# A change to a kernel

A Trainium2 kernel in raw Bass. Each change is traced through the code before it is run; then its result is given, and at the end why.

## The inputs

The reference program's inputs, by name, type and shape:

~~~text
r_user_features: int32 [512, 1]
r_candidate_features: int32 [512, 1]
r_recent_features: int32 [512, 50]
L0_rec_user_emb: float32 [12500, 128]
L0_rec_cand_emb: float32 [2500, 128]
L0_rec_recent_emb: float32 [50, 2500, 128]
L0_rec_gru_W_ih: float32 [384, 128]
L0_rec_gru_W_hh: float32 [384, 128]
L0_rec_gru_b_ih: float32 [384]
L0_rec_gru_b_hh: float32 [384]
L0_rec_att_W1: float32 [512, 32]
L0_rec_att_b1: float32 [32]
L0_rec_att_a1: float32 []
L0_rec_att_W2: float32 [32, 32]
L0_rec_att_b2: float32 [32]
L0_rec_att_a2: float32 []
L0_rec_att_W3: float32 [32, 1]
L0_rec_att_b3: float32 [1]
L0_rec_aug_Wr: float32 [256, 128]
L0_rec_aug_br: float32 [128]
L0_rec_aug_Wu: float32 [256, 128]
L0_rec_aug_bu: float32 [128]
L0_rec_aug_Wh: float32 [256, 128]
L0_rec_aug_bh: float32 [128]
L0_rec_dnn_W1: float32 [384, 128]
L0_rec_dnn_b1: float32 [128]
L0_rec_bn1_g: float32 [128]
L0_rec_bn1_b: float32 [128]
L0_rec_dnn_a1: float32 []
L0_rec_dnn_W2: float32 [128, 64]
L0_rec_dnn_b2: float32 [64]
L0_rec_bn2_g: float32 [64]
L0_rec_bn2_b: float32 [64]
L0_rec_dnn_a2: float32 []
L0_rec_dnn_W3: float32 [64, 1]
L0_rec_dnn_b3: float32 [1]
~~~

## The kernel

This version passes the check below.

~~~python
import concourse.bass as bass
from concourse import mybir
from contextlib import ExitStack
B = 512
P = 128
NC = B // P
T = 50
CANDS = 2500
USERS = 12500
H2 = 64
A = 32
G = P // A
LAG = 5
FIRST = LAG + 1
RING = 8
AHEAD = 4
LOOPS = (T - FIRST - AHEAD) // RING
EPS = 1e-5
(IH_R, IH_Z, IH_N, HH_R, HH_Z, HH_N, AUG_R, AUG_U, AUG_H, DNN_B1, BN1_G, BN1_B, ATT_B1, ATT_B2,
 DNN_B2, BN2_G, BN2_B, ATT_A1, ATT_A2, DNN_A1, DNN_A2, ATT_B3, DNN_B3, SMALL) = range(24)
(W_IR, W_IZ, W_IN, W_HR, W_HZ, W_HN, W_ARX, W_AUX, W_AHX, W_ARH, W_AUH, W_AHH,
 W_DU, W_DC, W_DH, WEIGHTS) = range(16)
SPLIT = W_AUH + 1
def recommender(nc, recent_idx, user_idx, cand_idx, user_emb, cand_emb, recent_emb,
                weights, small, att_w1, att_w2, att_w3, dnn_w2, dnn_w3, out):
    fp32 = mybir.dt.float32
    fp32r = mybir.dt.float32r
    i32 = mybir.dt.int32
    ALU = mybir.AluOpType
    ACT = mybir.ActivationFunctionType
    with ExitStack() as ctx:
        def sb(name, shape, dt=fp32):
            return ctx.enter_context(nc.sbuf_tensor(name, shape, dt))
        def sem(name):
            return ctx.enter_context(nc.semaphore(name))
        w = sb("w", [P, WEIGHTS, P])
        w_hi = sb("w_hi", [P, SPLIT, P], fp32r)
        w_lo = sb("w_lo", [P, SPLIT, P], fp32r)
        sm = sb("sm", [P, SMALL])
        bias_r = sb("bias_r", [P, 1])
        bias_z = sb("bias_z", [P, 1])
        att_nb2 = sb("att_nb2", [P, 1])
        att_na2 = sb("att_na2", [P, 1])
        w1 = sb("w1", [P, 4, A])
        w1_hs = sb("w1_hs", [P, A])
        w1_c = sb("w1_c", [P, G, A])
        w2_diag = sb("w2_diag", [P, P])
        w3_diag = sb("w3_diag", [P, G])
        d2 = sb("d2", [P, H2])
        d3 = sb("d3", [H2, 1])
        identity = sb("identity", [P, P])
        idx_raw = sb("idx_raw", [P, T + 2, NC], i32)
        idx_off = sb("idx_off", [P, T + 2, NC], i32)
        idx_neg = sb("idx_neg", [P, T + 2, NC])
        idx_flt = sb("idx_flt", [P, T + 2, NC])
        idx_all = sb("idx_all", [P, T + 2, NC], i32)
        idx_now = sb("idx_now", [P, 2, AHEAD, NC], i32)
        fix_raw = sb("fix_raw", [P, 2, NC], i32)
        fix_neg = sb("fix_neg", [P, 2, NC])
        fix_flt = sb("fix_flt", [P, 2, NC])
        fix_idx = sb("fix_idx", [P, 2, NC], i32)
        rows = sb("rows", [P, RING, NC, P])
        fix_rows = sb("fix_rows", [P, 2, NC, P])
        x_hi = sb("x_hi", [P, 2, B], fp32r)
        x_lo = sb("x_lo", [P, 2, B], fp32r)
        user_t = sb("user_t", [P, B])
        cand_t = sb("cand_t", [P, B])
        h = sb("h", [P, RING, B])
        h_hi = sb("h_hi", [P, RING, B], fp32r)
        h_lo = sb("h_lo", [P, RING, B], fp32r)
        r = sb("r", [P, B])
        z = sb("z", [P, B])
        rhn = sb("rhn", [P, B])
        n_pre = sb("n_pre", [P, B])
        n = sb("n", [P, B])
        zh = sb("zh", [P, B])
        zn = sb("zn", [P, B])
        hc = sb("hc", [P, G, B])
        att_c = sb("att_c", [P, B])
        att_v1 = sb("att_v1", [P, B])
        att_n1 = sb("att_n1", [P, B])
        att_o1 = sb("att_o1", [P, B])
        att_p2 = sb("att_p2", [P, B])
        att_n2 = sb("att_n2", [P, B])
        att_o2 = sb("att_o2", [P, B])
        score = sb("score", [G, B])
        score_all = sb("score_all", [P, 2, G, B])
        score_dram = nc.dram_tensor("score_dram", [G, B], fp32, kind="Internal").ap()
        ah = sb("ah", [P, 2, B])
        ah_hi = sb("ah_hi", [P, B], fp32r)
        ah_lo = sb("ah_lo", [P, B], fp32r)
        ar = sb("ar", [P, B])
        au = sb("au", [P, B])
        su = sb("su", [P, B])
        rh = sb("rh", [P, B])
        hhat = sb("hhat", [P, B])
        keep = sb("keep", [P, B])
        take = sb("take", [P, B])
        dx = sb("dx", [P, B])
        dy = sb("dy", [P, B])
        dn = sb("dn", [P, B])
        dz1 = sb("dz1", [P, B])
        dz2 = sb("dz2", [H2, B])
        stats = sb("stats", [P, 6])
        aggr = sb("aggr", [P, 2])
        var_eps = sb("var_eps", [P, 1])
        std = sb("std", [P, 1])
        rstd = sb("rstd", [P, 1])
        gain = sb("gain", [P, 1])
        mgain = sb("mgain", [P, 1])
        shift = sb("shift", [P, 1])
        y = sb("y", [1, B])
        def bank(name):
            return ctx.enter_context(nc.psum_tensor(name, [P, B], fp32))
        ps_r, ps_z, ps_nx, ps_nh = bank("ps_r"), bank("ps_z"), bank("ps_nx"), bank("ps_nh")
        ps_x, ps_att, ps_au = bank("ps_x"), bank("ps_att"), bank("ps_au")
        ps_a = bank("ps_a")
        idx_loaded, small_loaded, w_loaded, att_loaded, dnn_loaded = map(
            sem, ("idx_loaded", "small_loaded", "w_loaded", "att_loaded", "dnn_loaded"))
        diag_cleared, identity_step, offsets_made = map(sem, ("diag_cleared", "identity_step", "offsets_made"))
        idx_step, idx_ready, idx_copied = map(sem, ("idx_step", "idx_ready", "idx_copied"))
        gathered = [sem(f"gathered{s}") for s in range(RING)]
        fix_gathered = sem("fix_gathered")
        setup_step, w_ready, states_zeroed = map(sem, ("setup_step", "w_ready", "states_zeroed"))
        fix_turned, fix_copied, cand_done, att_c_ready = map(
            sem, ("fix_turned", "fix_copied", "cand_done", "att_c_ready"))
        x_turned, x_hi_ready, x_lo_ready = map(sem, ("x_turned", "x_hi_ready", "x_lo_ready"))
        nx_done, r_done, nh_done, z_done = map(sem, ("nx_done", "r_done", "nh_done", "z_done"))
        r_ready, z_ready, n_ready = map(sem, ("r_ready", "z_ready", "n_ready"))
        rhn_ready, n_pre_ready, zh_ready, zn_ready = map(sem, ("rhn_ready", "n_pre_ready", "zh_ready", "zn_ready"))
        h_ready, h_hi_ready, h_lo_ready, hc_ready = map(sem, ("h_ready", "h_hi_ready", "h_lo_ready", "hc_ready"))
        att1_done, att2_done, att3_done = map(sem, ("att1_done", "att2_done", "att3_done"))
        v1_ready, n1_ready, o1_ready, p2_ready, n2_ready, o2_ready = map(
            sem, ("v1_ready", "n1_ready", "o1_ready", "p2_ready", "n2_ready", "o2_ready"))
        score_ready, score_stored = map(sem, ("score_ready", "score_stored"))
        spread = [sem(f"spread{j}") for j in range(G)]
        ar_done, au_done, ah_done = map(sem, ("ar_done", "au_done", "ah_done"))
        ar_ready, au_ready, hhat_ready = map(sem, ("ar_ready", "au_ready", "hhat_ready"))
        rh_ready, su_ready, keep_ready, take_ready, ah_ready, ah_hi_ready, ah_lo_ready = map(
            sem, ("rh_ready", "su_ready", "keep_ready", "take_ready", "ah_ready", "ah_hi_ready", "ah_lo_ready"))
        dnn1_done, dnn2_done, dnn3_done, dnn_step, var_ready, std_ready, y_ready, stored = map(
            sem, ("dnn1_done", "dnn2_done", "dnn3_done", "dnn_step", "var_ready", "std_ready", "y_ready", "stored"))
        def col(c, parts=P):
            return sm[0:parts, c:c + 1]
        def exists(i, k):
            return 0 <= RING * i + k < T if isinstance(i, int) else True
        def count(eng, semaphore, value):
            if not isinstance(value, int) or value > 0:
                eng.wait_ge(semaphore, value)
        def ends_group(i, k):
            return exists(i, k) and (k % G == G - 1 or (isinstance(i, int) and RING * i + k == T - 1))
        def group(i, k):
            return (RING // G) * i + k // G
        def run(eng, step):
            for k in range(FIRST):
                step(0, k)
            with eng.Fori(0, LOOPS) as i:
                for k in range(FIRST, FIRST + RING):
                    step(i, k)
            for k in range(FIRST, T + LAG + 1 - RING * LOOPS):
                step(LOOPS, k)
        block = ctx.enter_context(nc.Block())
        @block.sync
        def _(sp):
            sp.dma_start(idx_raw[:, 0:T, :], recent_idx).then_inc(idx_loaded, 16)
            sp.dma_start(fix_raw[:, 0, :], user_idx).then_inc(idx_loaded, 16)
            sp.dma_start(fix_raw[:, 1, :], cand_idx).then_inc(idx_loaded, 16)
            sp.dma_start(w[:, 0:SPLIT, :], weights[:, 0:SPLIT, :]).then_inc(w_loaded, 16)
            sp.dma_start(sm[:], small).then_inc(small_loaded, 16)
            sp.dma_start(w[:, SPLIT:WEIGHTS, :], weights[:, SPLIT:WEIGHTS, :]).then_inc(w_loaded, 16)
            sp.dma_start(w1[:], att_w1).then_inc(att_loaded, 16)
            sp.dma_start(d2[:], dnn_w2).then_inc(dnn_loaded, 16)
            sp.dma_start(d3[:], dnn_w3).then_inc(dnn_loaded, 16)
            sp.wait_ge(diag_cleared, 2)
            for j in range(G):
                block_j = slice(A * j, A * (j + 1))
                sp.dma_start(w2_diag[block_j, block_j], att_w2).then_inc(att_loaded, 16)
                sp.dma_start(w3_diag[block_j, j:j + 1], att_w3).then_inc(att_loaded, 16)
            for g in range(-(-T // G)):
                sp.wait_ge(score_ready, g + 1)
                for j in range(G):
                    count(sp, spread[j], 16 * g)
                sp.dma_start(score_dram, score[:]).then_inc(score_stored, 16)
                sp.wait_ge(score_stored, 16 * g + 16)
                count(sp, su_ready, G * g - G)
                for j in range(min(G, T - G * g)):
                    sp.dma_start(score_all[:, g % 2, j, :], score_dram[j:j + 1, :].broadcast_to([P, B]))\
                        .then_inc(spread[j], 16)
            sp.wait_ge(y_ready, 1)
            sp.dma_start(out, y[:]).then_inc(stored, 16)
            sp.wait_ge(stored, 16)
        @block.gpsimd
        def _(pool):
            nc.gpsimd.iota(idx_off[:], pattern=[[CANDS, T + 2], [0, NC]], base=0,
                           channel_multiplier=0).then_inc(offsets_made, 1)
            nc.gpsimd.memset(identity[:], 0.0).then_inc(identity_step, 1)
            pool.wait_ge(identity_step, 1)
            nc.gpsimd.affine_select(out=identity[:], in_=identity[:], compare_op=ALU.not_equal, fill=1.0,
                                    base=0, pattern=[[-1, P]], channel_multiplier=1).then_inc(identity_step, 1)
            def place_indices(i, k):
                half = (k // AHEAD) % 2
                if not (isinstance(i, int) and RING * i + k < 2 * AHEAD):
                    last = k - AHEAD - 1
                    pool.wait_ge(gathered[last % RING], 16 * NC * (i + last // RING + 1))
                nc.gpsimd.tensor_copy(idx_now[:, half], idx_all[:, bass.ds(RING * i + k, AHEAD), :])\
                    .then_inc(idx_copied, 1)
            def gather(i, k, chunks=range(NC)):
                for c in chunks:
                    nc.gpsimd.indirect_dma_start(
                        rows[:, k % RING, c, :], None, recent_emb,
                        bass.IndirectOffsetOnAxis(ap=idx_now[:, (k // AHEAD) % 2, k % AHEAD, c:c + 1], axis=0))\
                        .then_inc(gathered[k % RING], 16)
            pool.wait_ge(idx_ready, 1)
            place_indices(0, 0)
            place_indices(0, AHEAD)
            pool.wait_ge(idx_copied, 2)
            gather(0, 0)
            for f, table in enumerate((user_emb, cand_emb)):
                for c in range(NC):
                    nc.gpsimd.indirect_dma_start(
                        fix_rows[:, f, c, :], None, table,
                        bass.IndirectOffsetOnAxis(ap=fix_idx[:, f, c:c + 1], axis=0)).then_inc(fix_gathered, 16)
            for k in range(1, AHEAD):
                gather(0, k)
            def step(i, k):
                t = RING * i + k
                if exists(i, k + AHEAD):
                    gather(i, k + AHEAD, (0, 1))
                if (k + 1) % AHEAD == 0 and exists(i, k + 1 + AHEAD):
                    place_indices(i, k + 1 + AHEAD)
                    pool.wait_ge(idx_copied, (RING // AHEAD) * i + (k + 1) // AHEAD + 2)
                if exists(i, k):
                    pool.wait_ge(z_ready, t + 1)
                    count(pool, h_ready, t)
                    nc.gpsimd.tensor_tensor(zh[:], z[:], h[:, (k - 1) % RING, :], ALU.mult).then_inc(zh_ready, 1)
                if exists(i, k + AHEAD):
                    gather(i, k + AHEAD, (2,))
                if exists(i, k):
                    pool.wait_ge(h_ready, t + 1)
                    nc.gpsimd.tensor_tensor(hc[:, k % G, :], h[:, k % RING, :], cand_t[:], ALU.mult)\
                        .then_inc(hc_ready, 1)
                if exists(i, k - LAG):
                    s = t - LAG
                    pool.wait_ge(spread[(k - LAG) % G], 16 * group(i, k - LAG) + 16)
                    pool.wait_ge(au_ready, s + 1)
                    nc.gpsimd.tensor_tensor(su[:], au[:], score_all[:, ((k - LAG) // G) % 2, (k - LAG) % G, :],
                                            ALU.mult).then_inc(su_ready, 1)
                if exists(i, k + AHEAD):
                    gather(i, k + AHEAD, (3,))
            pool.wait_ge(fix_copied, 2)
            pool.wait_ge(states_zeroed, 6)
            run(pool, step)
        @block.scalar
        def _(act):
            def split_x(i, k):
                act.wait_ge(x_turned, RING * i + k + 1)
                nc.scalar.activation(x_hi[:, k % 2, :], ps_x[:], ACT.Copy).then_inc(x_hi_ready, 1)
            for f, dst in enumerate((user_t, cand_t)):
                act.wait_ge(fix_turned, f + 1)
                nc.scalar.activation(dst[:], ps_x[:], ACT.Copy).then_inc(fix_copied, 1)
            split_x(0, 0)
            split_x(0, 1)
            def step(i, k):
                t = RING * i + k
                s = t - LAG
                gru, aug = exists(i, k), exists(i, k - LAG)
                if ends_group(i, k - 2):
                    g = group(i, k - 2)
                    act.wait_ge(att3_done, g + 1)
                    count(act, score_stored, 16 * g)
                    nc.scalar.activation(score[:], ps_att[0:G, :], ACT.Sigmoid, bias=col(ATT_B3, G))\
                        .then_inc(score_ready, 1)
                if gru:
                    act.wait_ge(r_done, t + 1)
                    nc.scalar.activation(r[:], ps_r[:], ACT.Sigmoid, bias=bias_r[:]).then_inc(r_ready, 1)
                    act.wait_ge(z_done, t + 1)
                    nc.scalar.activation(z[:], ps_z[:], ACT.Sigmoid, bias=bias_z[:]).then_inc(z_ready, 1)
                if exists(i, k + 2):
                    split_x(i, k + 2)
                if gru:
                    act.wait_ge(n_pre_ready, t + 1)
                    nc.scalar.activation(n[:], n_pre[:], ACT.Tanh, bias=col(IH_N)).then_inc(n_ready, 1)
                if aug:
                    act.wait_ge(ar_done, s + 1)
                    nc.scalar.activation(ar[:], ps_a[:], ACT.Sigmoid, bias=col(AUG_R)).then_inc(ar_ready, 1)
                    act.wait_ge(au_done, s + 1)
                    nc.scalar.activation(au[:], ps_au[:], ACT.Sigmoid, bias=col(AUG_U)).then_inc(au_ready, 1)
                if gru:
                    act.wait_ge(h_ready, t + 1)
                    nc.scalar.activation(h_hi[:, k % RING, :], h[:, k % RING, :], ACT.Copy).then_inc(h_hi_ready, 1)
                if ends_group(i, k - 1):
                    act.wait_ge(att2_done, group(i, k - 1) + 1)
                    nc.scalar.activation(att_p2[:], ps_att[:], ACT.Relu, bias=col(ATT_B2)).then_inc(p2_ready, 1)
                    nc.scalar.activation(att_n2[:], ps_att[:], ACT.Relu, bias=att_nb2[:], scale=-1.0).then_inc(n2_ready, 1)
                if aug:
                    act.wait_ge(ah_done, s + 1)
                    nc.scalar.activation(hhat[:], ps_a[:], ACT.Tanh, bias=col(AUG_H)).then_inc(hhat_ready, 1)
            run(act, step)
            for layer, parts in ((0, P), (1, H2)):
                act.wait_ge(var_ready, layer + 1)
                nc.scalar.activation(std[0:parts], var_eps[0:parts], ACT.Sqrt).then_inc(std_ready, 1)
        @block.vector
        def _(dve):
            nc.vector.memset(w2_diag[:], 0.0).then_inc(diag_cleared, 1)
            nc.vector.memset(w3_diag[:], 0.0).then_inc(diag_cleared, 1)
            for state in (h, h_hi, h_lo):
                last = state[:, RING - 1, :]
                nc.vector.memset(last.bitcast(fp32) if state is not h else last, 0.0).then_inc(states_zeroed, 1)
            nc.vector.memset(ah[:, 1, :], 0.0).then_inc(states_zeroed, 1)
            for state in (ah_hi, ah_lo):
                nc.vector.memset(state[:].bitcast(fp32), 0.0).then_inc(states_zeroed, 1)
            nc.vector.memset(idx_all[:], 0).then_inc(idx_step, 1)
            dve.wait_ge(idx_loaded, 48)
            steps = 1
            def idx_op(ins):
                nonlocal steps
                steps += 1
                ins.then_inc(idx_step, 1)
                dve.wait_ge(idx_step, steps)
            idx_op(nc.vector.tensor_scalar(idx_neg[:, 0:T, :], idx_raw[:, 0:T, :], 0.0, float(CANDS), ALU.is_lt, ALU.mult))
            idx_op(nc.vector.tensor_tensor(idx_flt[:, 0:T, :], idx_raw[:, 0:T, :], idx_neg[:, 0:T, :], ALU.add))
            idx_op(nc.vector.tensor_scalar(idx_flt[:, 0:T, :], idx_flt[:, 0:T, :], 0.0, float(CANDS - 1), ALU.max, ALU.min))
            for f, size in enumerate((USERS, CANDS)):
                idx_op(nc.vector.tensor_scalar(fix_neg[:, f, :], fix_raw[:, f, :], 0.0, float(size), ALU.is_lt, ALU.mult))
                idx_op(nc.vector.tensor_tensor(fix_flt[:, f, :], fix_raw[:, f, :], fix_neg[:, f, :], ALU.add))
                idx_op(nc.vector.tensor_scalar(fix_idx[:, f, :], fix_flt[:, f, :], 0.0, float(size - 1), ALU.max, ALU.min))
            dve.wait_ge(offsets_made, 1)
            nc.vector.tensor_tensor(idx_all[:, 0:T, :], idx_flt[:, 0:T, :], idx_off[:, 0:T, :], ALU.add)\
                .then_inc(idx_ready, 1)
            dve.wait_ge(w_loaded, 32)
            nc.vector.tensor_copy(w_hi[:], w[:, 0:SPLIT, :]).then_inc(setup_step, 1)
            dve.wait_ge(setup_step, 1)
            nc.vector.tensor_tensor(w_lo[:], w[:, 0:SPLIT, :], w_hi[:].bitcast(fp32), ALU.subtract).then_inc(w_ready, 1)
            dve.wait_ge(small_loaded, 16)
            nc.vector.tensor_tensor(bias_r[:], col(IH_R), col(HH_R), ALU.add).then_inc(w_ready, 1)
            nc.vector.tensor_tensor(bias_z[:], col(IH_Z), col(HH_Z), ALU.add).then_inc(w_ready, 1)
            nc.vector.tensor_scalar(att_nb2[:], col(ATT_B2), -1.0, None, ALU.mult).then_inc(w_ready, 1)
            nc.vector.tensor_scalar(att_na2[:], col(ATT_A2), -1.0, None, ALU.mult).then_inc(w_ready, 1)
            dve.wait_ge(att_loaded, 16 * (1 + 2 * G))
            nc.vector.tensor_tensor(w1_hs[:], w1[:, 0, :], w1[:, 2, :], ALU.add).then_inc(w_ready, 1)
            for j in range(G):
                nc.vector.tensor_tensor(w1_c[:, j, :], w1[:, 1, :], w1[:, 2, :], ALU.subtract).then_inc(w_ready, 1)
            dve.wait_ge(cand_done, 1)
            nc.vector.tensor_scalar(att_c[:], ps_att[:], col(ATT_B1), None, ALU.add).then_inc(att_c_ready, 1)
            def split_x(i, k):
                dve.wait_ge(x_hi_ready, RING * i + k + 1)
                nc.vector.tensor_tensor(x_lo[:, k % 2, :], ps_x[:], x_hi[:, k % 2, :].bitcast(fp32),
                                        ALU.subtract).then_inc(x_lo_ready, 1)
            split_x(0, 0)
            split_x(0, 1)
            def step(i, k):
                t = RING * i + k
                s = t - LAG
                gru, aug = exists(i, k), exists(i, k - LAG)
                slot = k % RING
                if exists(i, k - LAG - 1):
                    new = ah[:, (k - LAG - 1) % 2, :]
                    dve.wait_ge(hhat_ready, s)
                    nc.vector.tensor_tensor(take[:], su[:], hhat[:], ALU.mult).then_inc(take_ready, 1)
                    dve.wait_ge(keep_ready, s)
                    dve.wait_ge(take_ready, s)
                    nc.vector.tensor_tensor(new, take[:], keep[:], ALU.subtract).then_inc(ah_ready, 1)
                    dve.wait_ge(ah_ready, s)
                    nc.vector.tensor_copy(ah_hi[:], new).then_inc(ah_hi_ready, 1)
                    dve.wait_ge(ah_hi_ready, s)
                    nc.vector.tensor_tensor(ah_lo[:], new, ah_hi[:].bitcast(fp32), ALU.subtract).then_inc(ah_lo_ready, 1)
                if gru:
                    dve.wait_ge(nh_done, t + 1)
                    dve.wait_ge(r_ready, t + 1)
                    nc.vector.scalar_tensor_tensor(out=rhn[:], in0=ps_nh[:], scalar=col(HH_N), in1=r[:],
                                                   op0=ALU.add, op1=ALU.mult).then_inc(rhn_ready, 1)
                    dve.wait_ge(nx_done, t + 1)
                    dve.wait_ge(rhn_ready, t + 1)
                    nc.vector.tensor_tensor(n_pre[:], ps_nx[:], rhn[:], ALU.add).then_inc(n_pre_ready, 1)
                if exists(i, k + 2):
                    split_x(i, k + 2)
                if ends_group(i, k - 1):
                    g = group(i, k - 1)
                    dve.wait_ge(att1_done, g + 1)
                    nc.vector.tensor_tensor(att_v1[:], ps_att[:], att_c[:], ALU.add).then_inc(v1_ready, 1)
                    dve.wait_ge(v1_ready, g + 1)
                    nc.vector.tensor_scalar(att_n1[:], att_v1[:], 0.0, col(ATT_A1), ALU.min, ALU.mult).then_inc(n1_ready, 1)
                    dve.wait_ge(n1_ready, g + 1)
                    nc.vector.scalar_tensor_tensor(out=att_o1[:], in0=att_v1[:], scalar=0.0, in1=att_n1[:],
                                                   op0=ALU.max, op1=ALU.add).then_inc(o1_ready, 1)
                if gru:
                    dve.wait_ge(n_ready, t + 1)
                    nc.vector.scalar_tensor_tensor(out=zn[:], in0=z[:], scalar=1.0, in1=n[:],
                                                   op0=ALU.subtract, op1=ALU.mult).then_inc(zn_ready, 1)
                    dve.wait_ge(zh_ready, t + 1)
                    dve.wait_ge(zn_ready, t + 1)
                    nc.vector.tensor_tensor(h[:, slot, :], zh[:], zn[:], ALU.subtract).then_inc(h_ready, 1)
                if aug:
                    old = ah[:, (k - LAG - 1) % 2, :]
                    dve.wait_ge(ar_ready, s + 1)
                    count(dve, ah_ready, s)
                    nc.vector.tensor_tensor(rh[:], ar[:], old, ALU.mult).then_inc(rh_ready, 1)
                if gru:
                    dve.wait_ge(h_ready, t + 1)
                    dve.wait_ge(h_hi_ready, t + 1)
                    nc.vector.tensor_tensor(h_lo[:, slot, :], h[:, slot, :], h_hi[:, slot, :].bitcast(fp32),
                                            ALU.subtract).then_inc(h_lo_ready, 1)
                if aug:
                    dve.wait_ge(su_ready, s + 1)
                    nc.vector.scalar_tensor_tensor(out=keep[:], in0=su[:], scalar=1.0, in1=old,
                                                   op0=ALU.subtract, op1=ALU.mult).then_inc(keep_ready, 1)
                if ends_group(i, k - 1):
                    dve.wait_ge(p2_ready, g + 1)
                    dve.wait_ge(n2_ready, g + 1)
                    nc.vector.scalar_tensor_tensor(out=att_o2[:], in0=att_n2[:], scalar=att_na2[:], in1=att_p2[:],
                                                   op0=ALU.mult, op1=ALU.add).then_inc(o2_ready, 1)
            run(dve, step)
            done = 0
            def link(ins):
                nonlocal done
                done += 1
                ins.then_inc(dnn_step, 1)
                dve.wait_ge(dnn_step, done)
            for layer, (parts, ps, made, b, g_, b_, a, dst) in enumerate((
                    (P, ps_r, dnn1_done, DNN_B1, BN1_G, BN1_B, DNN_A1, dz1),
                    (H2, ps_z, dnn2_done, DNN_B2, BN2_G, BN2_B, DNN_A2, dz2))):
                on = slice(0, parts)
                dve.wait_ge(made, 1)
                link(nc.vector.tensor_scalar(dx[on], ps[on], col(b, parts), None, ALU.add))
                link(nc.vector.bn_stats(stats[on], dx[on]))
                link(nc.vector.bn_aggr(aggr[on], stats[on]))
                nc.vector.tensor_scalar(var_eps[on], aggr[on, 1:2], EPS, None, ALU.add).then_inc(var_ready, 1)
                dve.wait_ge(std_ready, layer + 1)
                link(nc.vector.reciprocal(rstd[on], std[on]))
                link(nc.vector.tensor_tensor(gain[on], rstd[on], col(g_, parts), ALU.mult))
                link(nc.vector.tensor_tensor(mgain[on], aggr[on, 0:1], gain[on], ALU.mult))
                link(nc.vector.tensor_tensor(shift[on], col(b_, parts), mgain[on], ALU.subtract))
                link(nc.vector.tensor_scalar(dy[on], dx[on], gain[on], shift[on], ALU.mult, ALU.add))
                link(nc.vector.tensor_scalar(dn[on], dy[on], 0.0, col(a, parts), ALU.min, ALU.mult))
                link(nc.vector.scalar_tensor_tensor(out=dst[on], in0=dy[on], scalar=0.0, in1=dn[on],
                                                    op0=ALU.max, op1=ALU.add))
            dve.wait_ge(dnn3_done, 1)
            nc.vector.tensor_scalar(y[:], ps_nx[0:1, :], col(DNN_B3, 1), None, ALU.add).then_inc(y_ready, 1)
        @block.tensor
        def _(pe):
            mm = nc.tensor.matmul
            def turn(src, semaphore):
                for c in range(NC):
                    last = nc.tensor.transpose(ps_x[:, c * P:(c + 1) * P], src[:, c, :], identity[:])
                last.then_inc(semaphore, 1)
            def turn_x(i, k):
                pe.wait_ge(gathered[k % RING], 16 * NC * (i + k // RING + 1))
                turn(rows[:, k % RING], x_turned)
            def exact(ps, block_, hi, lo, start, stop):
                mm(ps[:], w_hi[:, block_, :], hi, start=start, stop=False)
                mm(ps[:], w_lo[:, block_, :], hi, start=False, stop=False)
                return mm(ps[:], w_hi[:, block_, :], lo, start=False, stop=stop)
            def input_gate(i, k, ps, block_, read, closed):
                pe.wait_ge(x_lo_ready, RING * i + k + 1)
                count(pe, read, RING * i + k)
                return exact(ps, block_, x_hi[:, k % 2, :], x_lo[:, k % 2, :], True, closed)
            pe.wait_ge(identity_step, 2)
            pe.wait_ge(fix_gathered, 16 * 2 * NC)
            turn(fix_rows[:, 0], fix_turned)
            pe.wait_ge(fix_copied, 1)
            turn(fix_rows[:, 1], fix_turned)
            pe.wait_ge(fix_copied, 2)
            turn_x(0, 0)
            pe.wait_ge(w_ready, 6 + G)
            mm(ps_att[:], w1_c[:].rearrange("p g a -> p (g a)"), cand_t[:], start=True, stop=True).then_inc(cand_done, 1)
            pe.wait_ge(x_lo_ready, 1)
            turn_x(0, 1)
            input_gate(0, 0, ps_r, W_IR, r_ready, False)
            input_gate(0, 0, ps_nx, W_IN, n_pre_ready, True).then_inc(nx_done, 1)
            input_gate(0, 0, ps_z, W_IZ, z_ready, False)
            pe.wait_ge(states_zeroed, 6)
            def step(i, k):
                t = RING * i + k
                s = t - LAG
                gru, aug = exists(i, k), exists(i, k - LAG)
                prev = (k - 1) % RING
                if gru:
                    hi, lo = h_hi[:, prev, :], h_lo[:, prev, :]
                    count(pe, h_hi_ready, t)
                    mm(ps_r[:], w_hi[:, W_HR, :], hi, start=False, stop=False)
                    mm(ps_r[:], w_lo[:, W_HR, :], hi, start=False, stop=False)
                    count(pe, rhn_ready, t)
                    mm(ps_nh[:], w_hi[:, W_HN, :], hi, start=True, stop=False)
                    mm(ps_nh[:], w_lo[:, W_HN, :], hi, start=False, stop=False)
                    count(pe, h_lo_ready, t)
                    mm(ps_r[:], w_hi[:, W_HR, :], lo, start=False, stop=True).then_inc(r_done, 1)
                    mm(ps_nh[:], w_hi[:, W_HN, :], lo, start=False, stop=True).then_inc(nh_done, 1)
                    exact(ps_z, W_HZ, hi, lo, False, True).then_inc(z_done, 1)
                if exists(i, k + 2):
                    count(pe, x_lo_ready, t + 2)
                    turn_x(i, k + 2)
                if aug:
                    slot = (k - LAG) % RING
                    state_hi, state_lo = h_hi[:, slot, :], h_lo[:, slot, :]
                    count(pe, au_ready, s)
                    exact(ps_au, W_AUX, state_hi, state_lo, True, False)
                    count(pe, hhat_ready, s)
                    exact(ps_a, W_ARX, state_hi, state_lo, True, False)
                if exists(i, k + 1):
                    input_gate(i, k + 1, ps_r, W_IR, r_ready, False)
                if aug:
                    count(pe, ah_hi_ready, s)
                    mm(ps_a[:], w_hi[:, W_ARH, :], ah_hi[:], start=False, stop=False)
                    mm(ps_a[:], w_lo[:, W_ARH, :], ah_hi[:], start=False, stop=False)
                    count(pe, ah_lo_ready, s)
                    mm(ps_a[:], w_hi[:, W_ARH, :], ah_lo[:], start=False, stop=True).then_inc(ar_done, 1)
                    exact(ps_au, W_AUH, ah_hi[:], ah_lo[:], False, True).then_inc(au_done, 1)
                if exists(i, k + 1):
                    input_gate(i, k + 1, ps_nx, W_IN, n_pre_ready, True).then_inc(nx_done, 1)
                if ends_group(i, k - 1):
                    g = group(i, k - 1)
                    pe.wait_ge(o1_ready, g + 1)
                    mm(ps_att[:], w2_diag[:], att_o1[:], start=True, stop=True).then_inc(att2_done, 1)
                if aug:
                    pe.wait_ge(ar_ready, s + 1)
                    exact(ps_a, W_AHX, state_hi, state_lo, True, False)
                    pe.wait_ge(rh_ready, s + 1)
                    mm(ps_a[:], w[:, W_AHH, :], rh[:], start=False, stop=True).then_inc(ah_done, 1)
                if exists(i, k + 1):
                    input_gate(i, k + 1, ps_z, W_IZ, z_ready, False)
                if ends_group(i, k - 1):
                    pe.wait_ge(o2_ready, g + 1)
                    mm(ps_att[0:G, :], w3_diag[:], att_o2[:], start=True, stop=True).then_inc(att3_done, 1)
                if ends_group(i, k):
                    first = k - k % G
                    count(pe, score_ready, group(i, k))
                    pe.wait_ge(hc_ready, t + 1)
                    for j in range(G):
                        mm(ps_att[A * j:A * (j + 1), :], w1_hs[:], h[:, (first + j) % RING, :], start=True, stop=False)
                    for j in range(G):
                        last = mm(ps_att[A * j:A * (j + 1), :], w1[:, 3, :], hc[:, j, :], start=False, stop=True)
                    last.then_inc(att1_done, 1)
            run(pe, step)
            pe.wait_ge(w_loaded, 32)
            mm(ps_r[:], w[:, W_DU, :], user_t[:], start=True, stop=False)
            mm(ps_r[:], w[:, W_DC, :], cand_t[:], start=False, stop=False)
            pe.wait_ge(ah_ready, T)
            mm(ps_r[:], w[:, W_DH, :], ah[:, (T - 1) % 2, :], start=False, stop=True).then_inc(dnn1_done, 1)
            pe.wait_ge(dnn_loaded, 32)
            pe.wait_ge(dnn_step, 10)
            mm(ps_z[0:H2, :], d2[:], dz1[:], start=True, stop=True).then_inc(dnn2_done, 1)
            pe.wait_ge(dnn_step, 20)
            mm(ps_nx[0:1, :], d3[:], dz2[:], start=True, stop=True).then_inc(dnn3_done, 1)
def kernel(**inputs):
    import numpy as np
    import concourse.bacc as bacc
    from concourse.bass_utils import run_bass_kernel_spmd
    x = {name.replace("L0_rec_", ""): np.asarray(a) for name, a in inputs.items()}
    def rows_of(a, n):
        return a.reshape(n, P, a.shape[1]).transpose(1, 0, 2)
    def chunks(idx):
        return np.ascontiguousarray(idx.reshape(NC, P, -1).transpose(1, 2, 0))
    ih, hh = rows_of(x["gru_W_ih"], 3), rows_of(x["gru_W_hh"], 3)
    wr, wu, wh = (rows_of(x[k], 2) for k in ("aug_Wr", "aug_Wu", "aug_Wh"))
    dnn = rows_of(x["dnn_W1"], 3)
    weights = np.empty((P, WEIGHTS, P), np.float32)
    for block, a in ((W_IR, ih[:, 0].T), (W_IZ, ih[:, 1].T), (W_IN, ih[:, 2].T),
                     (W_HR, hh[:, 0].T), (W_HZ, hh[:, 1].T), (W_HN, hh[:, 2].T),
                     (W_ARX, wr[:, 0]), (W_ARH, wr[:, 1]), (W_AUX, wu[:, 0]), (W_AUH, wu[:, 1]),
                     (W_AHH, wh[:, 0]), (W_AHX, wh[:, 1]), (W_DU, dnn[:, 0]), (W_DC, dnn[:, 1]), (W_DH, dnn[:, 2])):
        weights[:, block] = a
    small = np.zeros((P, SMALL), np.float32)
    for c, a in ((IH_R, x["gru_b_ih"][0:P]), (IH_Z, x["gru_b_ih"][P:2 * P]), (IH_N, x["gru_b_ih"][2 * P:]),
                 (HH_R, x["gru_b_hh"][0:P]), (HH_Z, x["gru_b_hh"][P:2 * P]), (HH_N, x["gru_b_hh"][2 * P:]),
                 (AUG_R, x["aug_br"]), (AUG_U, x["aug_bu"]), (AUG_H, x["aug_bh"]),
                 (DNN_B1, x["dnn_b1"]), (BN1_G, x["bn1_g"]), (BN1_B, x["bn1_b"]),
                 (ATT_B1, np.tile(x["att_b1"], G)), (ATT_B2, np.tile(x["att_b2"], G)),
                 (DNN_B2, x["dnn_b2"]), (BN2_G, x["bn2_g"]), (BN2_B, x["bn2_b"])):
        small[0:a.shape[0], c] = a
    for c, name in ((ATT_A1, "att_a1"), (ATT_A2, "att_a2"), (DNN_A1, "dnn_a1"), (DNN_A2, "dnn_a2"),
                    (ATT_B3, "att_b3"), (DNN_B3, "dnn_b3")):
        small[:, c] = x[name].reshape(())
    arrays = {
        "recent_idx": chunks(x["r_recent_features"]),
        "user_idx": chunks(x["r_user_features"])[:, 0],
        "cand_idx": chunks(x["r_candidate_features"])[:, 0],
        "user_emb": x["user_emb"],
        "cand_emb": x["cand_emb"],
        "recent_emb": x["recent_emb"].reshape(T * CANDS, P),
        "weights": weights,
        "small": small,
        "att_w1": rows_of(x["att_W1"], 4),
        "att_w2": x["att_W2"],
        "att_w3": x["att_W3"],
        "dnn_w2": x["dnn_W2"],
        "dnn_w3": x["dnn_W3"],
    }
    arrays = {name: np.ascontiguousarray(a) for name, a in arrays.items()}
    nc = bacc.Bacc("TRN2", target_bir_lowering=False, num_devices=1)
    aps = {name: nc.dram_tensor(name, a.shape, mybir.dt.from_np(a.dtype), kind="ExternalInput").ap()
           for name, a in arrays.items()}
    out = nc.dram_tensor("out", (1, B), mybir.dt.float32, kind="ExternalOutput").ap()
    recommender(nc, **aps, out=out)
    result = run_bass_kernel_spmd(nc, [arrays], core_ids=[0])
    return result.results[0]["out"].reshape(B, 1)
~~~

## The check

Each version is built for the chip and then run in the instruction-level simulator with its race detector on. The run must end, and the outputs must be finite and agree with the reference within bounds. A version can fail by a data race, a semaphore race, a deadlock, NaN or inf, wrong values, a read of memory that it has not written, or a refusal by the build. The simulator fills memory that was never written with NaN and refuses most reads of bytes that still belong to an earlier tile.

## Change 1, to the kernel above

~~~diff
--- before.py
+++ after.py
@@ -21,6 +21,7 @@
 (W_IR, W_IZ, W_IN, W_HR, W_HZ, W_HN, W_ARX, W_AUX, W_AHX, W_ARH, W_AUH, W_AHH,
  W_DU, W_DC, W_DH, WEIGHTS) = range(16)
 SPLIT = W_AUH + 1
+INPUT = W_IN + 1
 def recommender(nc, recent_idx, user_idx, cand_idx, user_emb, cand_emb, recent_emb,
                 weights, small, att_w1, att_w2, att_w3, dnn_w2, dnn_w3, out):
     fp32 = mybir.dt.float32
@@ -115,15 +116,18 @@
         ps_r, ps_z, ps_nx, ps_nh = bank("ps_r"), bank("ps_z"), bank("ps_nx"), bank("ps_nh")
         ps_x, ps_att, ps_au = bank("ps_x"), bank("ps_att"), bank("ps_au")
         ps_a = bank("ps_a")
+        fix_idx_loaded, input_w_loaded, rest_w_loaded = map(
+            sem, ("fix_idx_loaded", "input_w_loaded", "rest_w_loaded"))
         idx_loaded, small_loaded, w_loaded, att_loaded, dnn_loaded = map(
             sem, ("idx_loaded", "small_loaded", "w_loaded", "att_loaded", "dnn_loaded"))
         diag_cleared, identity_step, offsets_made = map(sem, ("diag_cleared", "identity_step", "offsets_made"))
         idx_step, idx_ready, idx_copied = map(sem, ("idx_step", "idx_ready", "idx_copied"))
         gathered = [sem(f"gathered{s}") for s in range(RING)]
-        fix_gathered = sem("fix_gathered")
-        setup_step, w_ready, states_zeroed = map(sem, ("setup_step", "w_ready", "states_zeroed"))
-        fix_turned, fix_copied, cand_done, att_c_ready = map(
-            sem, ("fix_turned", "fix_copied", "cand_done", "att_c_ready"))
+        fix_gathered = [sem("user_gathered"), sem("cand_gathered")]
+        setup_step, w_ready, bias_ready, states_zeroed = map(
+            sem, ("setup_step", "w_ready", "bias_ready", "states_zeroed"))
+        fix_turned, fix_copied, cand_done, att_c_ready, att_w_ready = map(
+            sem, ("fix_turned", "fix_copied", "cand_done", "att_c_ready", "att_w_ready"))
         x_turned, x_hi_ready, x_lo_ready = map(sem, ("x_turned", "x_hi_ready", "x_lo_ready"))
         nx_done, r_done, nh_done, z_done = map(sem, ("nx_done", "r_done", "nh_done", "z_done"))
         r_ready, z_ready, n_ready = map(sem, ("r_ready", "z_ready", "n_ready"))
@@ -163,11 +167,12 @@
         @block.sync
         def _(sp):
             sp.dma_start(idx_raw[:, 0:T, :], recent_idx).then_inc(idx_loaded, 16)
-            sp.dma_start(fix_raw[:, 0, :], user_idx).then_inc(idx_loaded, 16)
-            sp.dma_start(fix_raw[:, 1, :], cand_idx).then_inc(idx_loaded, 16)
-            sp.dma_start(w[:, 0:SPLIT, :], weights[:, 0:SPLIT, :]).then_inc(w_loaded, 16)
+            sp.dma_start(fix_raw[:, 0, :], user_idx).then_inc(fix_idx_loaded, 16)
+            sp.dma_start(fix_raw[:, 1, :], cand_idx).then_inc(fix_idx_loaded, 16)
+            sp.dma_start(w[:, 0:INPUT, :], weights[:, 0:INPUT, :]).then_inc(input_w_loaded, 16)
+            sp.dma_start(w[:, INPUT:SPLIT, :], weights[:, INPUT:SPLIT, :]).then_inc(w_loaded, 16)
             sp.dma_start(sm[:], small).then_inc(small_loaded, 16)
-            sp.dma_start(w[:, SPLIT:WEIGHTS, :], weights[:, SPLIT:WEIGHTS, :]).then_inc(w_loaded, 16)
+            sp.dma_start(w[:, SPLIT:WEIGHTS, :], weights[:, SPLIT:WEIGHTS, :]).then_inc(rest_w_loaded, 16)
             sp.dma_start(w1[:], att_w1).then_inc(att_loaded, 16)
             sp.dma_start(d2[:], dnn_w2).then_inc(dnn_loaded, 16)
             sp.dma_start(d3[:], dnn_w3).then_inc(dnn_loaded, 16)
@@ -210,16 +215,18 @@
                         rows[:, k % RING, c, :], None, recent_emb,
                         bass.IndirectOffsetOnAxis(ap=idx_now[:, (k // AHEAD) % 2, k % AHEAD, c:c + 1], axis=0))\
                         .then_inc(gathered[k % RING], 16)
+            def gather_fixed(f, table):
+                for c in range(NC):
+                    nc.gpsimd.indirect_dma_start(
+                        fix_rows[:, f, c, :], None, table,
+                        bass.IndirectOffsetOnAxis(ap=fix_idx[:, f, c:c + 1], axis=0)).then_inc(fix_gathered[f], 16)
             pool.wait_ge(idx_ready, 1)
             place_indices(0, 0)
             place_indices(0, AHEAD)
             pool.wait_ge(idx_copied, 2)
             gather(0, 0)
-            for f, table in enumerate((user_emb, cand_emb)):
-                for c in range(NC):
-                    nc.gpsimd.indirect_dma_start(
-                        fix_rows[:, f, c, :], None, table,
-                        bass.IndirectOffsetOnAxis(ap=fix_idx[:, f, c:c + 1], axis=0)).then_inc(fix_gathered, 16)
+            pool.wait_ge(idx_ready, 2)
+            gather_fixed(1, cand_emb)
             for k in range(1, AHEAD):
                 gather(0, k)
             def step(i, k):
@@ -247,18 +254,20 @@
                                             ALU.mult).then_inc(su_ready, 1)
                 if exists(i, k + AHEAD):
                     gather(i, k + AHEAD, (3,))
-            pool.wait_ge(fix_copied, 2)
+            pool.wait_ge(fix_copied, 1)
             pool.wait_ge(states_zeroed, 6)
             run(pool, step)
+            gather_fixed(0, user_emb)
         @block.scalar
         def _(act):
             def split_x(i, k):
                 act.wait_ge(x_turned, RING * i + k + 1)
                 nc.scalar.activation(x_hi[:, k % 2, :], ps_x[:], ACT.Copy).then_inc(x_hi_ready, 1)
-            for f, dst in enumerate((user_t, cand_t)):
-                act.wait_ge(fix_turned, f + 1)
-                nc.scalar.activation(dst[:], ps_x[:], ACT.Copy).then_inc(fix_copied, 1)
             split_x(0, 0)
+            act.wait_ge(small_loaded, 16)
+            act.wait_ge(bias_ready, 4)
+            act.wait_ge(fix_turned, 1)
+            nc.scalar.activation(cand_t[:], ps_att[:], ACT.Copy).then_inc(fix_copied, 1)
             split_x(0, 1)
             def step(i, k):
                 t = RING * i + k
@@ -296,57 +305,63 @@
                     act.wait_ge(ah_done, s + 1)
                     nc.scalar.activation(hhat[:], ps_a[:], ACT.Tanh, bias=col(AUG_H)).then_inc(hhat_ready, 1)
             run(act, step)
+            act.wait_ge(fix_turned, 2)
+            nc.scalar.activation(user_t[:], ps_x[:], ACT.Copy).then_inc(fix_copied, 1)
             for layer, parts in ((0, P), (1, H2)):
                 act.wait_ge(var_ready, layer + 1)
                 nc.scalar.activation(std[0:parts], var_eps[0:parts], ACT.Sqrt).then_inc(std_ready, 1)
         @block.vector
         def _(dve):
-            nc.vector.memset(w2_diag[:], 0.0).then_inc(diag_cleared, 1)
-            nc.vector.memset(w3_diag[:], 0.0).then_inc(diag_cleared, 1)
-            for state in (h, h_hi, h_lo):
-                last = state[:, RING - 1, :]
-                nc.vector.memset(last.bitcast(fp32) if state is not h else last, 0.0).then_inc(states_zeroed, 1)
-            nc.vector.memset(ah[:, 1, :], 0.0).then_inc(states_zeroed, 1)
-            for state in (ah_hi, ah_lo):
-                nc.vector.memset(state[:].bitcast(fp32), 0.0).then_inc(states_zeroed, 1)
             nc.vector.memset(idx_all[:], 0).then_inc(idx_step, 1)
-            dve.wait_ge(idx_loaded, 48)
             steps = 1
             def idx_op(ins):
                 nonlocal steps
                 steps += 1
                 ins.then_inc(idx_step, 1)
                 dve.wait_ge(idx_step, steps)
+            dve.wait_ge(idx_loaded, 16)
             idx_op(nc.vector.tensor_scalar(idx_neg[:, 0:T, :], idx_raw[:, 0:T, :], 0.0, float(CANDS), ALU.is_lt, ALU.mult))
             idx_op(nc.vector.tensor_tensor(idx_flt[:, 0:T, :], idx_raw[:, 0:T, :], idx_neg[:, 0:T, :], ALU.add))
             idx_op(nc.vector.tensor_scalar(idx_flt[:, 0:T, :], idx_flt[:, 0:T, :], 0.0, float(CANDS - 1), ALU.max, ALU.min))
+            dve.wait_ge(offsets_made, 1)
+            nc.vector.tensor_tensor(idx_all[:, 0:T, :], idx_flt[:, 0:T, :], idx_off[:, 0:T, :], ALU.add)\
+                .then_inc(idx_ready, 1)
+            dve.wait_ge(fix_idx_loaded, 32)
             for f, size in enumerate((USERS, CANDS)):
                 idx_op(nc.vector.tensor_scalar(fix_neg[:, f, :], fix_raw[:, f, :], 0.0, float(size), ALU.is_lt, ALU.mult))
                 idx_op(nc.vector.tensor_tensor(fix_flt[:, f, :], fix_raw[:, f, :], fix_neg[:, f, :], ALU.add))
-                idx_op(nc.vector.tensor_scalar(fix_idx[:, f, :], fix_flt[:, f, :], 0.0, float(size - 1), ALU.max, ALU.min))
-            dve.wait_ge(offsets_made, 1)
-            nc.vector.tensor_tensor(idx_all[:, 0:T, :], idx_flt[:, 0:T, :], idx_off[:, 0:T, :], ALU.add)\
-                .then_inc(idx_ready, 1)
-            dve.wait_ge(w_loaded, 32)
-            nc.vector.tensor_copy(w_hi[:], w[:, 0:SPLIT, :]).then_inc(setup_step, 1)
-            dve.wait_ge(setup_step, 1)
-            nc.vector.tensor_tensor(w_lo[:], w[:, 0:SPLIT, :], w_hi[:].bitcast(fp32), ALU.subtract).then_inc(w_ready, 1)
-            dve.wait_ge(small_loaded, 16)
-            nc.vector.tensor_tensor(bias_r[:], col(IH_R), col(HH_R), ALU.add).then_inc(w_ready, 1)
-            nc.vector.tensor_tensor(bias_z[:], col(IH_Z), col(HH_Z), ALU.add).then_inc(w_ready, 1)
-            nc.vector.tensor_scalar(att_nb2[:], col(ATT_B2), -1.0, None, ALU.mult).then_inc(w_ready, 1)
-            nc.vector.tensor_scalar(att_na2[:], col(ATT_A2), -1.0, None, ALU.mult).then_inc(w_ready, 1)
-            dve.wait_ge(att_loaded, 16 * (1 + 2 * G))
-            nc.vector.tensor_tensor(w1_hs[:], w1[:, 0, :], w1[:, 2, :], ALU.add).then_inc(w_ready, 1)
-            for j in range(G):
-                nc.vector.tensor_tensor(w1_c[:, j, :], w1[:, 1, :], w1[:, 2, :], ALU.subtract).then_inc(w_ready, 1)
-            dve.wait_ge(cand_done, 1)
-            nc.vector.tensor_scalar(att_c[:], ps_att[:], col(ATT_B1), None, ALU.add).then_inc(att_c_ready, 1)
+                last = nc.vector.tensor_scalar(fix_idx[:, f, :], fix_flt[:, f, :], 0.0, float(size - 1), ALU.max, ALU.min)
+            last.then_inc(idx_ready, 1)
+            nc.vector.memset(w2_diag[:], 0.0).then_inc(diag_cleared, 1)
+            nc.vector.memset(w3_diag[:], 0.0).then_inc(diag_cleared, 1)
+            parts = (slice(0, INPUT), slice(INPUT, SPLIT))
+            for part, arrived in zip(parts, (input_w_loaded, w_loaded)):
+                dve.wait_ge(arrived, 16)
+                nc.vector.tensor_copy(w_hi[:, part, :], w[:, part, :]).then_inc(setup_step, 1)
+                dve.wait_ge(setup_step, 1 if part is parts[0] else 2)
+                nc.vector.tensor_tensor(w_lo[:, part, :], w[:, part, :], w_hi[:, part, :].bitcast(fp32),
+                                        ALU.subtract).then_inc(w_ready, 1)
+            nc.vector.memset(h[:, RING - 1, :], 0.0).then_inc(states_zeroed, 1)
+            nc.vector.memset(ah[:, 1, :], 0.0).then_inc(states_zeroed, 1)
+            for state in (h_hi[:, RING - 1, :], h_lo[:, RING - 1, :], ah_hi[:], ah_lo[:]):
+                nc.vector.memset(state.bitcast(fp32), 0.0).then_inc(states_zeroed, 1)
             def split_x(i, k):
                 dve.wait_ge(x_hi_ready, RING * i + k + 1)
                 nc.vector.tensor_tensor(x_lo[:, k % 2, :], ps_x[:], x_hi[:, k % 2, :].bitcast(fp32),
                                         ALU.subtract).then_inc(x_lo_ready, 1)
+            dve.wait_ge(small_loaded, 16)
+            nc.vector.tensor_tensor(bias_r[:], col(IH_R), col(HH_R), ALU.add).then_inc(bias_ready, 1)
+            nc.vector.tensor_tensor(bias_z[:], col(IH_Z), col(HH_Z), ALU.add).then_inc(bias_ready, 1)
+            nc.vector.tensor_scalar(att_nb2[:], col(ATT_B2), -1.0, None, ALU.mult).then_inc(bias_ready, 1)
+            nc.vector.tensor_scalar(att_na2[:], col(ATT_A2), -1.0, None, ALU.mult).then_inc(bias_ready, 1)
+            dve.wait_ge(att_loaded, 16 * (1 + 2 * G))
+            nc.vector.tensor_tensor(w1_hs[:], w1[:, 0, :], w1[:, 2, :], ALU.add)
+            for j in range(G):
+                last = nc.vector.tensor_tensor(w1_c[:, j, :], w1[:, 1, :], w1[:, 2, :], ALU.subtract)
+            last.then_inc(att_w_ready, 1)
             split_x(0, 0)
+            dve.wait_ge(cand_done, 1)
+            nc.vector.tensor_scalar(att_c[:], ps_au[:], col(ATT_B1), None, ALU.add).then_inc(att_c_ready, 1)
             split_x(0, 1)
             def step(i, k):
                 t = RING * i + k
@@ -400,15 +415,15 @@
                     dve.wait_ge(h_hi_ready, t + 1)
                     nc.vector.tensor_tensor(h_lo[:, slot, :], h[:, slot, :], h_hi[:, slot, :].bitcast(fp32),
                                             ALU.subtract).then_inc(h_lo_ready, 1)
-                if aug:
-                    dve.wait_ge(su_ready, s + 1)
-                    nc.vector.scalar_tensor_tensor(out=keep[:], in0=su[:], scalar=1.0, in1=old,
-                                                   op0=ALU.subtract, op1=ALU.mult).then_inc(keep_ready, 1)
                 if ends_group(i, k - 1):
                     dve.wait_ge(p2_ready, g + 1)
                     dve.wait_ge(n2_ready, g + 1)
                     nc.vector.scalar_tensor_tensor(out=att_o2[:], in0=att_n2[:], scalar=att_na2[:], in1=att_p2[:],
                                                    op0=ALU.mult, op1=ALU.add).then_inc(o2_ready, 1)
+                if aug:
+                    dve.wait_ge(su_ready, s + 1)
+                    nc.vector.scalar_tensor_tensor(out=keep[:], in0=su[:], scalar=1.0, in1=old,
+                                                   op0=ALU.subtract, op1=ALU.mult).then_inc(keep_ready, 1)
             run(dve, step)
             done = 0
             def link(ins):
@@ -439,13 +454,13 @@
         @block.tensor
         def _(pe):
             mm = nc.tensor.matmul
-            def turn(src, semaphore):
+            def turn(src, ps, semaphore):
                 for c in range(NC):
-                    last = nc.tensor.transpose(ps_x[:, c * P:(c + 1) * P], src[:, c, :], identity[:])
+                    last = nc.tensor.transpose(ps[:, c * P:(c + 1) * P], src[:, c, :], identity[:])
                 last.then_inc(semaphore, 1)
             def turn_x(i, k):
                 pe.wait_ge(gathered[k % RING], 16 * NC * (i + k // RING + 1))
-                turn(rows[:, k % RING], x_turned)
+                turn(rows[:, k % RING], ps_x, x_turned)
             def exact(ps, block_, hi, lo, start, stop):
                 mm(ps[:], w_hi[:, block_, :], hi, start=start, stop=False)
                 mm(ps[:], w_lo[:, block_, :], hi, start=False, stop=False)
@@ -455,20 +470,19 @@
                 count(pe, read, RING * i + k)
                 return exact(ps, block_, x_hi[:, k % 2, :], x_lo[:, k % 2, :], True, closed)
             pe.wait_ge(identity_step, 2)
-            pe.wait_ge(fix_gathered, 16 * 2 * NC)
-            turn(fix_rows[:, 0], fix_turned)
-            pe.wait_ge(fix_copied, 1)
-            turn(fix_rows[:, 1], fix_turned)
-            pe.wait_ge(fix_copied, 2)
             turn_x(0, 0)
-            pe.wait_ge(w_ready, 6 + G)
-            mm(ps_att[:], w1_c[:].rearrange("p g a -> p (g a)"), cand_t[:], start=True, stop=True).then_inc(cand_done, 1)
-            pe.wait_ge(x_lo_ready, 1)
-            turn_x(0, 1)
+            pe.wait_ge(w_ready, 2)
             input_gate(0, 0, ps_r, W_IR, r_ready, False)
             input_gate(0, 0, ps_nx, W_IN, n_pre_ready, True).then_inc(nx_done, 1)
             input_gate(0, 0, ps_z, W_IZ, z_ready, False)
+            pe.wait_ge(fix_gathered[1], 16 * NC)
+            turn(fix_rows[:, 1], ps_att, fix_turned)
+            pe.wait_ge(fix_copied, 1)
+            pe.wait_ge(att_w_ready, 1)
+            mm(ps_au[:], w1_c[:].rearrange("p g a -> p (g a)"), cand_t[:], start=True, stop=True).then_inc(cand_done, 1)
+            turn_x(0, 1)
             pe.wait_ge(states_zeroed, 6)
+            pe.wait_ge(rest_w_loaded, 16)
             def step(i, k):
                 t = RING * i + k
                 s = t - LAG
@@ -511,13 +525,13 @@
                     g = group(i, k - 1)
                     pe.wait_ge(o1_ready, g + 1)
                     mm(ps_att[:], w2_diag[:], att_o1[:], start=True, stop=True).then_inc(att2_done, 1)
+                if exists(i, k + 1):
+                    input_gate(i, k + 1, ps_z, W_IZ, z_ready, False)
                 if aug:
                     pe.wait_ge(ar_ready, s + 1)
                     exact(ps_a, W_AHX, state_hi, state_lo, True, False)
                     pe.wait_ge(rh_ready, s + 1)
                     mm(ps_a[:], w[:, W_AHH, :], rh[:], start=False, stop=True).then_inc(ah_done, 1)
-                if exists(i, k + 1):
-                    input_gate(i, k + 1, ps_z, W_IZ, z_ready, False)
                 if ends_group(i, k - 1):
                     pe.wait_ge(o2_ready, g + 1)
                     mm(ps_att[0:G, :], w3_diag[:], att_o2[:], start=True, stop=True).then_inc(att3_done, 1)
@@ -531,7 +545,9 @@
                         last = mm(ps_att[A * j:A * (j + 1), :], w1[:, 3, :], hc[:, j, :], start=False, stop=True)
                     last.then_inc(att1_done, 1)
             run(pe, step)
-            pe.wait_ge(w_loaded, 32)
+            pe.wait_ge(fix_gathered[0], 16 * NC)
+            turn(fix_rows[:, 0], ps_x, fix_turned)
+            pe.wait_ge(fix_copied, 2)
             mm(ps_r[:], w[:, W_DU, :], user_t[:], start=True, stop=False)
             mm(ps_r[:], w[:, W_DC, :], cand_t[:], start=False, stop=False)
             pe.wait_ge(ah_ready, T)
~~~

### Trace

**Step 1. Hunks in order.**
- `INPUT = 3`; `SPLIT` stays 11.
- New semaphores `fix_idx_loaded`, `input_w_loaded`, `rest_w_loaded`, `bias_ready`, `att_w_ready`; `fix_gathered` becomes a pair.
- SP: the `w` load is cut in three, with new semaphores for it and for the fixed indices.
- Pool: candidate rows gathered after `idx_ready` 2, user rows after `run`; start wait is `fix_copied` 1.
- ACT: `cand_t` now copied from `ps_att` between the two `split_x` calls; `user_t` copied from `ps_x` after `run`.
- DVE set-up: reordered, fewer increments, `att_c` read from `ps_au`.
- DVE step: `keep` moves behind `att_o2`.
- PE set-up: gates of step 0 first, candidates through `ps_att`, product into `ps_au`.
- PE step: the `ps_z` input gate moves ahead of the `W_AHX` group.
- PE tail: user rows turned into `ps_x`.

**Step 2. Loads and counts.** `idx_loaded` gets one DMA and is awaited at 16. `fix_idx_loaded` gets two and is awaited at the full 32, so no partial mixture of increments passes it. `input_w_loaded`, `w_loaded` and `rest_w_loaded` each get one DMA and are awaited at 16. The ranges 0:3, 3:11 and 11:15 cover every block used. Who orders the raw read of block 11, `w[:, W_AHH, :]`? PE has `pe.wait_ge(rest_w_loaded, 16)` before `step`, which also covers blocks 12 to 14 at the tail.

**Step 3. Index chain.** The `idx_all` memset makes `idx_step` 1; the first `idx_op` waits for 2, so the memset is complete before the final add rewrites the array. Three index ops reach 4, and the add makes `idx_ready` 1. Each fixed table takes two waited ops, reaching 6 and then 8, and its clamp reads a finished `fix_flt`. The clamp for f=0 carries no increment. Can the user gather see stale `fix_idx[:, 0, :]`? The f=1 clamp follows on the same DVE queue and gives `idx_ready` 2. The Trainium skill (PSUM material) describes that queue as strict FIFO. Pool waits for 2 before either fixed gather. Sizes still match: f=0 USERS, f=1 CANDS.

**Step 4. Weights and small operands.** `w_hi` part 0 makes `setup_step` 1, awaited; part 1 makes 2, awaited. Both `w_lo` parts make `w_ready` 2, exactly what PE awaits. The old `w_ready` count of `6 + G` also protected the biases and attention weights. Biases: ACT now waits `small_loaded` 16 and `bias_ready` 4 before its first biased activation; four instructions increment it. Attention weights: `w1_hs` and three `w1_c` blocks have no increments, and the fourth `w1_c` makes `att_w_ready` 1. PE waits for it before reading `w1_c`, and every later `w1_hs` read follows it. Since DVE passed `att_loaded` 144 first, `w1[:, 3, :]`, `w2_diag` and `w3_diag` are covered too. Those diagonal DMAs need `diag_cleared` 2, issued by DVE well before that wait, so no circle forms.

**Step 5. Start-up order by hand.**
- Pool passes `idx_ready` 1, gathers slot 0, passes `idx_ready` 2, gathers the candidates, then slots 1 to 3.
- PE turns slot 0, `x_turned` 1. ACT makes `x_hi_ready` 1. DVE reaches `split_x(0, 0)` after biases and attention weights, `x_lo_ready` 1.
- PE passes `w_ready` 2, runs three gates, waits `fix_gathered[1]` 64, and turns candidates into `ps_att`, `fix_turned` 1.
- ACT copies `cand_t`, `fix_copied` 1. PE forms `ps_au`, `cand_done` 1. DVE reads it into `att_c`.
- PE turns slot 1, `x_turned` 2. ACT then DVE split it.

No wait points backward. Does turning slot 1 overwrite `ps_x` while it is read? `input_gate(0, 0, ...)` already waited for `x_lo_ready` 1, which follows both reads.

**Step 6. Borrowed banks.** `ps_att` is first rewritten by PE for `cand_done`'s successor use at step 3, after `fix_copied` 1, so ACT's read is over. `ps_au` is next written at k=5 under `count(pe, au_ready, 0)`, which emits no wait. Is the DVE read of `att_c` finished? PE at step 0 waits `x_lo_ready` 2, whose instruction stands behind the `att_c` read in the DVE FIFO. That closes the bank. Both later uses open with `start=True`, so bits left by the transposes or product do not matter.

**Step 7. Zeroed state.** One `h`, one `ah` and four bitcast memsets make 6. PE and Pool await 6. The `ah_hi` and `ah_lo` whole tiles, and slot 7 of `h_hi` and `h_lo`, keep the former coverage. Pool's `cand_t` read follows `fix_copied` 1, which is now the candidate copy.

**Step 8. Moved `keep`.** At k=8, group 1 (t=4 to 7) ends at k-1. DVE awaits `p2_ready` 2 before `keep` for s=3. ACT reaches p2 after `ar`, `au` and `h_hi`; PE reaches att2 after `o1_ready` 2. None needs this `keep`; its first need is `ah` at k=9. Could Pool overwrite `su` first? Its next write, at k=9, waits `h_ready` 10, and DVE issues that after `keep` of k=8 and `take` of k=9. In the tail, k=50 to 55, no `h_ready` is awaited, but `au_ready` s+2 needs PE to pass `ah_lo_ready` s+1, again behind both reads. `old` and `g` are still set earlier in the same step.

**Step 9. Moved `ps_z` gate.** At step t it waits `z_ready` t+1 and `x_lo_ready` t+2. ACT issues that z before its aug work, and the `ps_r` gate earlier in the step already passed the same `x_lo_ready`. A middle trip, t=20, asks 21 and 22, both available. It shares no bank with `ps_a`. The x slot is next overwritten only after a later PE turn.

**Step 10. Tail.** `LOOPS` is 5, and the tail runs t=46 to 55. Pool then gathers users; slot f=0 of `fix_rows` had no other user. PE waits `fix_gathered[0]` 64 and turns into `ps_x`, whose last readers ended with `x_lo_ready` 50. ACT, out of its loop, sees `fix_turned` 2 and makes `fix_copied` 2, awaited before `user_t` is read. ACT reaches its square roots only afterwards, and DVE's first `var_ready` depends on PE past that point, so the order holds. `ps_r`'s last read by ACT precedes the `ar` activations PE already awaited.

**Step 11. Weighing.** All engines and operands are legal: PE writes PSUM, ACT and DVE read it, at most one PSUM input each. The riskiest new access is DVE's read of `ps_au`, closed by PE's `x_lo_ready` 2 wait at step 0. A smaller risk is the set of DVE writes published by a later instruction's increment, which the FIFO order covers. The forecast is a pass.

Verdict before the run: it passes the check (chance of passing: 88 in 100).

### Result

The version passed the check.

## Why change 1 passed

A near version failed with a semaphore race:

~~~text
SemaphoreRace: DVE (I-1118) waits for semaphore $104 w_loaded >= 16, which can be met by SP (I-56) (incremented it to 16) and also by SP (I-58) (incremented it to 32): on hardware the wait may pass after either.
~~~

From that version to this one:

~~~diff
--- before.py
+++ after.py
@@ -117,5 +117,6 @@
         ps_x, ps_att, ps_au = bank("ps_x"), bank("ps_att"), bank("ps_au")
         ps_a = bank("ps_a")
-        fix_idx_loaded, input_w_loaded = map(sem, ("fix_idx_loaded", "input_w_loaded"))
+        fix_idx_loaded, input_w_loaded, rest_w_loaded = map(
+            sem, ("fix_idx_loaded", "input_w_loaded", "rest_w_loaded"))
         idx_loaded, small_loaded, w_loaded, att_loaded, dnn_loaded = map(
             sem, ("idx_loaded", "small_loaded", "w_loaded", "att_loaded", "dnn_loaded"))
@@ -172,5 +173,5 @@
             sp.dma_start(w[:, INPUT:SPLIT, :], weights[:, INPUT:SPLIT, :]).then_inc(w_loaded, 16)
             sp.dma_start(sm[:], small).then_inc(small_loaded, 16)
-            sp.dma_start(w[:, SPLIT:WEIGHTS, :], weights[:, SPLIT:WEIGHTS, :]).then_inc(w_loaded, 16)
+            sp.dma_start(w[:, SPLIT:WEIGHTS, :], weights[:, SPLIT:WEIGHTS, :]).then_inc(rest_w_loaded, 16)
             sp.dma_start(w1[:], att_w1).then_inc(att_loaded, 16)
             sp.dma_start(d2[:], dnn_w2).then_inc(dnn_loaded, 16)
@@ -482,4 +483,5 @@
             turn_x(0, 1)
             pe.wait_ge(states_zeroed, 6)
+            pe.wait_ge(rest_w_loaded, 16)
             def step(i, k):
                 t = RING * i + k
@@ -547,5 +549,4 @@
             turn(fix_rows[:, 0], ps_x, fix_turned)
             pe.wait_ge(fix_copied, 2)
-            pe.wait_ge(w_loaded, 32)
             mm(ps_r[:], w[:, W_DU, :], user_t[:], start=True, stop=False)
             mm(ps_r[:], w[:, W_DC, :], cand_t[:], start=False, stop=False)
~~~

The easiest place to break was the wait for the second slice of weights. DVE's loop does `dve.wait_ge(arrived, 16)` on `w_loaded`, then copies blocks 3 to 10. That wait means "slice landed" only if every other increment of the semaphore is ordered after the wait or after that slice's own increment. Here `w[:, INPUT:SPLIT, :]` alone increments `w_loaded`, and `w[:, SPLIT:WEIGHTS, :]` increments `rest_w_loaded`.

The near version sent both DMAs to `w_loaded`. Its message names DVE's wait for 16 and two SP increments, to 16 and to 32, either of which could meet it. The DMA page supplies the chip side: a DMA's engines finish independently and two in flight on one semaphore can fill each other's count, so 16 would not prove that blocks 3 to 10 had arrived. In the kernel before change 1 the semaphore was also shared, but every wait on it asked for the full 32.

The split leaves blocks 11 to 14 outside the waits on `input_w_loaded` and `w_loaded`. `pe.wait_ge(rest_w_loaded, 16)` before `step` covers the raw read `w[:, W_AHH, :]` and the tail blocks. `fix_idx_loaded` stays shared safely, because its only wait asks for 32, the sum of both DMAs. The rule comes from the message and the DMA page; the simulator pass does not settle the chip.

The trace in hindsight. The forecast was right. Step 2 decided it: it gives `input_w_loaded`, `w_loaded` and `rest_w_loaded` one DMA each against a wait of 16, contrasts `fix_idx_loaded` at the full 32, and closes the read of block 11. Recounted: `SPLIT` is 11, `INPUT` is 3, `att_loaded` totals 144, `idx_step` ends at 8, `states_zeroed` at 6, `LOOPS` is 5 and the tail runs t=46 to 55. The pass agrees with step 6 on the borrowed banks, step 8 on `su`, and steps 3 and 4 on writes published by a later DVE increment, in the checker only; behaviour on the chip was not run.

To carry over. When one load is cut into several DMAs so that work can start on an early part, check that each wait below the total is on a semaphore fed by that one DMA, or that each increment the wait does not count is ordered after the wait or after the increments it counts, and that every part, including the last, has a wait before its first reader.
